# A change to a kernel

A Trainium2 kernel in Tile. Each change is traced through the code before it is run; then its result is given, and at the end why.

## The inputs

The reference program's inputs, by name, type and shape:

~~~text
x: float32 [8, 512, 512]
ctx_2048: float32 [8, 64, 512]
mask_BxS2_ik0: int32 [8, 64]
g_xattn: float32 [1]
g_ffn: float32 [1]
L0_xattn_Wq: float32 [512, 512]
L0_xattn_bq: float32 [512]
L0_xattn_Wk: float32 [512, 512]
L0_xattn_bk: float32 [512]
L0_xattn_Wv: float32 [512, 512]
L0_xattn_bv: float32 [512]
L0_xattn_Wo: float32 [512, 512]
L0_xattn_bo: float32 [512]
L0_xattn_ln_gamma: float32 [512]
L0_xattn_ln_beta: float32 [512]
L0_xattn_residual_scale: float32 []
L0_ffn_gate_w: float32 [2048, 512]
L0_ffn_gate_b: float32 [2048]
L0_ffn_val_w: float32 [2048, 512]
L0_ffn_val_b: float32 [2048]
L0_ffn_out_w: float32 [512, 2048]
L0_ffn_out_b: float32 [512]
~~~

## The kernel

This version passes the check below. Parts that the changes do not touch are left out, as marked.

~~~python
import math
from contextlib import ExitStack
import concourse.bass as bass
import concourse.tile as tile
from concourse import mybir
from concourse.masks import make_identity
from concourse._compat import with_exitstack
F32 = mybir.dt.float32
BF16 = mybir.dt.bfloat16
I32 = mybir.dt.int32
U8 = mybir.dt.uint8
AF = mybir.ActivationFunctionType
ALU = mybir.AluOpType
AX = mybir.AxisListType
P = 128
# ... lines 16 to 19 left out
MAGIC = 12582912.0
# ... lines 21 to 48 left out
):
    nc = tc.nc
    NT, D = x.shape
    T, B = mask.shape
    S = NT // B
    F = gate_w.shape[1]
    NH = 16
    HD = D // NH
    DC = D // P
    FC = F // P
    ST = S // P
    CT = B * T // P
    NW = 512
# ... lines 62 to 67 stand in the diff
    psum = ctx.enter_context(tc.tile_pool(name="psum", bufs=4, space=bass.MemoryType.PSUM))
    psum4 = ctx.enter_context(tc.tile_pool(name="psum4", bufs=4, space=bass.MemoryType.PSUM))
    dram = ctx.enter_context(tc.tile_pool(name="dram", bufs=2, space=bass.MemoryType.DRAM))
    def bank():
        return psum.tile([P, NW], F32, tag="bank", name="bank")
    def bcast(vec, dst):
        nc.sync.dma_start(out=dst, in_=vec.partition_broadcast(P))
    ident = const.tile([P, P], F32, name="ident")
    make_identity(nc, ident)
# ... lines 77 to 80 left out
    magic = const.tile([P, 1], F32, name="magic")
    nc.gpsimd.memset(magic, MAGIC)
    nmagic = const.tile([P, 1], F32, name="nmagic")
    nc.gpsimd.memset(nmagic, -MAGIC)
    kT = const.tile([P, DC, B * T], F32, name="kT")
# ... lines 86 to 88 left out
    cT_in = [work.tile([P, B * T], F32, tag="prob", name="cT_in", bufs=4) for _ in range(DC)]
# ... lines 90 to 97 left out
    xt = {}
    def load_x(b):
        for t in range(b * ST, (b + 1) * ST):
            xt[t] = xpool.tile([P, D], F32, tag="x", name="x", bufs=16)
            nc.sync.dma_start(out=xt[t], in_=x[t * P : (t + 1) * P, :])
    load_x(0)
    mask_i = const.tile([P, B], I32, name="mask_i")
# ... lines 105 to 117 left out
    bet_bc = const.tile([P, D], F32, name="bet_bc")
    bcast(ln_beta, bet_bc)
    bo_bc = const.tile([P, D], F32, name="bo_bc")
    ob_bc = const.tile([P, D], F32, name="ob_bc")
    esc = const.tile([P, B], F32, name="esc")
    esh = const.tile([P, B], F32, name="esh")
    attend_f = const.tile([P, B], F32, name="attend_f")
    most = const.tile([P, B], F32, name="most")
    def constants():
# ... lines 127 to 129 left out
        nc.vector.tensor_scalar(esh, attend_f, 50.0, -50.0, ALU.mult, ALU.add)
        nc.scalar.activation(tg, scal[:, 0:2], AF.Tanh)
        nc.vector.tensor_scalar(rs[:, 0:1], scal[:, 2:3], 0.0, RES_SCALE_MAX, ALU.max, ALU.min)
        nc.vector.tensor_tensor(rs[:, 1:2], rs[:, 0:1], rs[:, 0:1], ALU.mult)
        nc.vector.tensor_scalar(gam_bc, gam_bc, tg[:, 0:1], None, ALU.mult)
        nc.vector.tensor_scalar(bet_bc, bet_bc, tg[:, 0:1], None, ALU.mult)
    def sum_bounds():
        ps = bank()
        nc.tensor.matmul(ps[:, 0:B], ones, attend_f, start=True, stop=True)
        nc.vector.tensor_scalar(most, ps[:, 0:B], 0.5, 1e21, ALU.is_lt, ALU.mult)
        nc.vector.tensor_scalar(most, most, 1e9, None, ALU.add)
    tg = const.tile([P, 2], F32, name="tg")
    rs = const.tile([P, 2], F32, name="rs")
    mvall = const.tile([P, B * ST, 2], F32, name="mvall")
    ksum = const.tile([P, DC], F32, name="ksum")
    nok = const.tile([P, B], F32, name="nok")
    def rsqrt(dst, var, n=1):
        nc.vector.tensor_scalar(dst, var, EPS, None, ALU.add)
        nc.gpsimd.tensor_tensor(dst, dst, mhalf[:, :n], ALU.pow)
    st_ = {}
    def ln1_stats(b):
        mv = work.tile([P, ST, 2], F32, tag="ln1_mv", name="ln1_mv", bufs=2)
        for t in range(ST):
            st = work.tile([P, 6], F32, tag="ln1_st", name="ln1_st", bufs=2)
            nc.vector.bn_stats(st, xt[b * ST + t])
            nc.vector.bn_aggr(mv[:, t, :], st)
# ... lines 156 to 177 stand in the diff
        for c in range(DC):
            nc.tensor.matmul(
                ps, wq_sb[:, c, o * P : (o + 1) * P], hT[:, c, :],
                start=(c == 0), stop=(c == DC - 1),
            )
        qT = work.tile([P, S], F32, tag="qT", name="qT", bufs=DC)
        nc.scalar.activation(qT, ps, AF.Identity, bias=bq_sb[:, o : o + 1])
        st_[b, "qT", o] = qT
    def pair_up(b):
        src = vtok[(b % 2) * T : (b % 2 + 1) * T, b // 2, :].rearrange(
            "p (a e j r d) -> p e r a j d", e=2, j=2, r=2, d=HD
        )
        for q in range(2):
            dst = vx[b % 2][q * T : (q + 1) * T].rearrange("p (a e) j d -> p e a j d", e=2)
            for e in range(2):
                nc.gpsimd.tensor_copy(dst[:, e], src[:, e, q ^ e])
    def scores(b, a, pool, tag, prpool=work, prtag="prob"):
# ... lines 195 to 206 left out
        for ps in banks:
            pr = prpool.tile([P, S], F32, tag=prtag, name=prtag, bufs=4)
            nc.scalar.activation(
                pr, ps, AF.Exp, scale=esc[:, b : b + 1], bias=esh[:, b : b + 1]
# ... lines 211 to 213 left out
    def sums(b, a):
        banks = bank(), bank()
        for q, ps in enumerate(banks):
            for r, pr in enumerate(st_[b, "pr", a]):
                rows = slice(q * T, (q + 1) * T)
                nc.tensor.matmul(
                    ps[r * HD : (r + 1) * HD, :], ones[rows, :HD], pr[rows, :],
                    start=True, stop=True,
                )
        den = work.tile([P, 2, S], F32, tag="den", name="den", bufs=1)
        for q, ps in enumerate(banks):
            nc.scalar.copy(den[:, q, :], ps)
        rows = dram.tile([4, 2 * S], F32, tag="rows", name="rows")
        nc.sync.dma_start(out=rows, in_=den[0:P:HD].rearrange("r q n -> r (q n)"))
        dense = work.tile([P, S // 16], F32, tag="dense", name="dense", bufs=2)
        nc.sync.dma_start(out=dense, in_=rows.rearrange("r (c n) -> (r c) n", n=S // 16))
        st_[b, "dense", a] = dense
    def spread(b, a):
        if a == 0:
            st_[b, "rden"] = work.tile([P, 2, S // 16], F32, tag="rden", name="rden", bufs=2)
        rden = st_[b, "rden"][:, a, :]
        nc.vector.reciprocal(rden, st_[b, "dense", a])
        over = dram.tile([4, 2, S], F32, tag="over", name="over")
        nc.sync.dma_start(
            out=over.rearrange("r q s -> r (q s)").rearrange("r (c n) -> (r c) n", n=S // 16),
            in_=rden,
        )
        R = work.tile([P, 2, S], F32, tag="R", name="R", bufs=1)
        for r in range(4):
            nc.sync.dma_start(
                out=R[r * HD : (r + 1) * HD], in_=over[r].partition_broadcast(HD)
            )
        st_[b, "R", a] = R
    def values(b, a):
        prs, R = st_[b, "pr", a], st_[b, "R", a]
        banks = bank(), bank()
        for e in range(2):
            for r in range(4):
                q = r % 2 ^ e
                rows = slice(q * T, (q + 1) * T)
                nc.tensor.matmul(
                    banks[q][r * HD : (r + 1) * HD, :],
                    vx[b % 2][rows, 2 * a + e, r // 2, :], prs[r][rows, :],
                    start=True, stop=True,
                )
        for q, ps in enumerate(banks):
            cT = work.tile([P, S], F32, tag="cT", name="cT", bufs=DC)
            nc.vector.tensor_tensor(cT, ps, R[:, q, :], ALU.mult)
            st_[b, "cT", 2 * a + q] = cT
    def check_sums(b):
        r = st_[b, "rden"].rearrange("p a n -> p (a n)")
        ok = work.tile([P, 2 * S // 16], F32, tag="ok", name="ok", bufs=1)
        nc.vector.tensor_scalar(ok, r, most[:, b : b + 1], None, ALU.is_le)
        nc.vector.scalar_tensor_tensor(
            ok, r, 2e-22, ok, ALU.is_ge, ALU.mult, accum_out=nok[:, b : b + 1]
        )
    def project_out(b, t):
        mv = mvall[:, b * ST + t, :]
        ps = bank()
        for c in range(DC):
            nc.tensor.matmul(
                ps, st_[b, "cT", c][:, t * P : (t + 1) * P], wo_sb[:, c, :],
                start=(c == 0), stop=(c == DC - 1),
            )
        if t == 0:
            st_[b, "d"] = work.tile([P, ST, D], F32, tag="d", name="d")
        d = st_[b, "d"][:, t, :]
        nc.vector.tensor_tensor(d, ps, bo_bc, ALU.add)
        st = work.tile([P, 6], F32, tag="lnd_st", name="lnd_st", bufs=2)
        nc.vector.bn_stats(st, d)
        nc.vector.bn_aggr(mv, st)
        nc.vector.scalar_tensor_tensor(d, d, mv[:, 0:1], gam_bc, ALU.subtract, ALU.mult)
    def add_delta(b):
        a = work.tile([P, ST], F32, tag="lnd_a", name="lnd_a", bufs=2)
        nc.vector.tensor_scalar(
            a, mvall[:, b * ST : (b + 1) * ST, 1], rs[:, 1:2], None, ALU.mult
        )
        rsqrt(a, a, ST)
        nc.vector.tensor_scalar(a, a, rs[:, 0:1], None, ALU.mult)
        for t in range(ST):
            xs = xt[b * ST + t]
            nc.vector.scalar_tensor_tensor(
                xs, st_[b, "d"][:, t, :], a[:, t : t + 1], xs, ALU.mult, ALU.add
            )
    def verdict():
        chk = work.tile([P, 4], F32, tag="chk", name="chk")
        ok = work.tile([P, B], F32, tag="chk_n", name="chk_n")
        nc.vector.tensor_scalar(ok, nok, DC * 16 - 0.5, None, ALU.is_gt)
        nc.vector.tensor_reduce(chk[:, 0:1], ok, AX.X, ALU.min)
        for i, t in enumerate((mvall.rearrange("p t s -> p (t s)"), ksum)):
            fin = work.tile([P, t.shape[1]], F32, tag=f"fin{i}", name=f"fin{i}")
            nc.vector.tensor_scalar(fin, t, 0.0, 0.0, ALU.mult, ALU.is_equal)
            nc.vector.tensor_reduce(chk[:, i + 1 : i + 2], fin, AX.X, ALU.min)
        nc.vector.tensor_reduce(chk[:, 3:4], chk[:, 0:3], AX.X, ALU.add)
        nc.vector.tensor_scalar(chk[:, 3:4], chk[:, 3:4], 2.5, None, ALU.is_lt)
        ps = bank()
        nc.tensor.matmul(ps[:, 0:1], ones, chk[:, 3:4], start=True, stop=True)
        nc.vector.tensor_copy(bad, ps[:, 0:1])
    FP8 = mybir.dt.float8e4
    weights = {}
    gw = const.tile([P, 3], F32, name="gw")
    unit = const.tile([P, 3], F32, name="unit")
    for name, chunks in (("gate", DC), ("val", DC), ("out", FC)):
        weights[name] = const.tile([P, chunks, F * DC // chunks], FP8, name=f"{name}_tern")
    def ternary_load(name, w, chunks):
        per = chunks // DC
        part = []
        for q in range(DC):
            raw = stage.tile([P, F], F32, tag="wraw", name="wraw", bufs=DC)
# ... lines 323 to 326 left out
            part.append(raw)
        acc = stage.tile([P, DC], F32, tag="acc", name="acc", bufs=2)
        half = stage.tile([P, 3], F32, tag="half", name="half", bufs=2)
        st_[name] = part, half, acc
    def magnitude(name, q):
        part, _, acc = st_[name]
        junk = stage.tile([P, F], FP8, tag="junk", name="junk")
        nc.scalar.activation(
            junk, part[q], AF.Abs, accum_out=acc[:, q : q + 1], saturate=False
        )
    def mean(i, name):
        _, half, acc = st_[name]
        tot = stage.tile([P, 1], F32, tag="tot", name="tot", bufs=2)
        nc.vector.tensor_reduce(tot, acc, AX.X, ALU.add)
        ps = bank()
        nc.tensor.matmul(ps[:, 0:1], ones, tot, start=True, stop=True)
        g = gw[:, i : i + 1]
        nc.vector.tensor_scalar(g, ps[:, 0:1], 1.0 / (F * D), 1e-5, ALU.mult, ALU.max)
        nc.vector.tensor_scalar(half[:, 0:1], g, 0.5, None, ALU.mult)
        nc.vector.tensor_scalar(half[:, 1:2], g, -0.5, None, ALU.mult)
        nc.vector.reciprocal(half[:, 2:3], g)
    def ternary(name, q, rounded):
        part, half, _ = st_[name]
        flat = weights[name].rearrange("p c n -> p (c n)").rearrange("p (q m) -> p q m", q=DC)
        if rounded:
            w = part[q]
            nc.scalar.activation(w, w, AF.Identity, scale=half[:, 2:3], bias=magic)
            nc.scalar.activation(flat[:, q, :], w, AF.Sign, bias=nmagic, saturate=False)
            return
        neg = stage.tile([P, F], BF16, tag="wneg", name="wneg")
        nc.vector.tensor_scalar(neg, part[q], half[:, 1:2], None, ALU.is_lt)
        nc.vector.scalar_tensor_tensor(
            flat[:, q, :], part[q], half[:, 0:1], neg, ALU.is_gt, ALU.subtract, saturate=False
        )
    brow = const.tile([4 * ROWS, 2, NW], BF16, name="brow")
    def bias_load():
        bt = stage.tile([P, 2 * NW], F32, tag="bt", name="bt")
        nc.sync.dma_start(out=bt, in_=gv_rows)
        st_["bt"] = bt
    def bias_rows():
        bt = st_["bt"]
        rg = stage.tile([P, 1], F32, tag="rg", name="rg")
        m3 = stage.tile([P, 3], F32, tag="m3", name="m3")
        for r in range(4):
            rows = slice(r * ROWS, (r + 1) * ROWS)
            nc.vector.reciprocal(rg[rows, :], gw[rows, r % 2 : r % 2 + 1])
        for i in range(3):
            nc.vector.tensor_reduce(
                m3[:, i : i + 1],
                ident.rearrange("p (r k) -> p r k", k=ROWS)[:, :, i : i + 7 : 3],
                AX.XY, ALU.add,
# ... lines 378 to 380 left out
        for i in range(3):
            bp = stage.tile([P, 2 * NW], BF16, tag="wneg", name="bp")
            nc.vector.tensor_copy(bp, bt)
            if i < 2:
                nc.vector.tensor_tensor(bt, bt, bp, ALU.subtract)
            if i == 0:
                nc.vector.tensor_scalar(flat, bp, m3[:, 0:1], None, ALU.mult)
            else:
                nc.vector.scalar_tensor_tensor(
                    flat, bp, m3[:, i : i + 1], flat, ALU.mult, ALU.add
                )
    u = const.tile([P, ST, P], BF16, name="u")
    nc.gpsimd.memset(u, 0.0)
# ... lines 394 to 425 stand in the diff
        ub = fp.tile([P, ST, 3], BF16, tag="ub", name="ub", bufs=2)
        ur = fp.tile([P, ST], F32, tag="ur", name="ur", bufs=2)
        nc.vector.tensor_copy(ub[:, :, 0], s)
        nc.vector.tensor_tensor(ur, s, ub[:, :, 0], ALU.subtract)
        nc.vector.tensor_copy(ub[:, :, 1], ur)
        nc.vector.tensor_tensor(ub[:, :, 2], ur, ub[:, :, 1], ALU.subtract)
        for r in range(4):
            nc.gpsimd.tensor_copy(
                u[:, :, r * ROWS : r * ROWS + 9].rearrange("p g (j i) -> p g j i", i=3),
                ub.unsqueeze(3).to_broadcast([P, ST, 3, 3]),
# ... lines 436 to 445 stand in the diff
        nc.sync.dma_start_transpose(out=xqT, in_=xq)
        st_[b, "xqT", i] = xqT
        st_[b, "h", i] = None
    def ffn_mid(b, i, jj):
        xqT, sgv, uT = st_[b, "xqT", i], *st_[b, "in"][1:]
        if jj == 0:
            st_[b, "h", i] = fp.tile([P, F], F32, tag="h", name="h", bufs=2)
        h = st_[b, "h", i]
        four = [psum4.tile([P, NW], F32, tag="four", name="four") for _ in range(4)]
        for r, ps in enumerate(four):
            rows = slice(r * ROWS, (r + 1) * ROWS)
            nc.tensor.matmul(ps, uT[rows, i, :], brow[rows, jj, :], start=True, stop=False)
        for r, ps in enumerate(four):
            cols = slice((2 * jj + r // 2) * NW, (2 * jj + r // 2 + 1) * NW)
            w = weights["val" if r % 2 else "gate"]
# ... lines 461 to 464 left out
        for k in range(2):
            cols = slice((2 * jj + k) * NW, (2 * jj + k + 1) * NW)
            gate = fp.tile([P, NW], F32, tag="gate", name="gate", bufs=3)
            nc.scalar.activation(gate, four[2 * k], AF.Silu, scale=sgv[:, 0, i : i + 1])
            nc.vector.scalar_tensor_tensor(
                h[:, cols], four[2 * k + 1], sgv[:, 1, i : i + 1], gate, ALU.mult, ALU.mult
            )
    def ffn_quant(b, i):
        h = st_[b, "h", i]
        gx = fp.tile([P, 1], F32, tag="h_g", name="h_g", bufs=4)
        nc.vector.tensor_reduce(gx, h, AX.X, ALU.max, apply_absolute_value=True)
        nc.vector.tensor_scalar(gx, gx, 1e-5, 1.0 / QMAX, ALU.max, ALU.mult)
        s = fp.tile([P, 1], F32, tag="h_s", name="h_s", bufs=4)
# ... lines 478 to 483 stand in the diff
            nc.scalar.activation(h[:, cols], h[:, cols], AF.Identity, scale=s, bias=magic)
            nc.vector.tensor_scalar(hq, h[:, cols], MAGIC, None, ALU.subtract)
# ... lines 486 to 492 stand in the diff
        for c in range(FC):
            hqT = st_[b, "hqT", i, c // (FC // 2)]
            nc.tensor.matmul(
                ps, hqT[:, c % (FC // 2), :], weights["out"][:, c, :],
                start=(c == 0), stop=(c == FC - 1),
            )
        o = fp.tile([P, D], F32, tag="o", name="o", bufs=2)
        nc.vector.scalar_tensor_tensor(o, ps, st_[b, "so", i], xt[t], ALU.mult, ALU.add)
        nc.sync.dma_start(out=out[t * P : (t + 1) * P, :], in_=o)
    staging, fp = ExitStack(), None
    stage = staging.enter_context(tc.tile_pool(name="stage", bufs=1, side="right"))
    ternary_load("gate", gate_w, DC)
# ... lines 505 to 507 left out
    bcast(out_b, ob_bc)
    ln1_stats(0)
    kbanks = [bank() for _ in range(DC)]
    for c in range(DC):
        for o in range(DC):
            nc.tensor.matmul(
                kbanks[o], wk_sb[c][:, o * P : (o + 1) * P], cT_in[c],
                start=(c == 0), stop=(c == DC - 1),
            )
    for o in range(DC):
        nc.scalar.activation(
            kT[:, o, :], kbanks[o], AF.Identity, bias=bk_sb[:, o : o + 1],
# ... lines 520 to 527 stand in the diff
            nc.tensor.matmul(
                ps, cT_in[c][:, t * P : (t + 1) * P], wv_sb[:, c, :],
                start=(c == 0), stop=(c == DC - 1),
            )
        nc.vector.tensor_tensor(vtok[:, t, :], ps, bv_bc, ALU.add)
        magnitude("gate", t)
    for r in range(4):
        src = wo.rearrange("(c g p) n -> g p c n", g=4, p=HD)[r]
        dst = wo_sb[r * HD : (r + 1) * HD]
        if r % 2 == 0:
            nc.sync.dma_start(out=dst, in_=src)
            continue
        for q in range(2):
# ... lines 541 to 710 stand in the diff
    tc: tile.TileContext,
    x: bass.AP,
    cx: bass.AP,
    mask: bass.AP,
    g_xattn: bass.AP,
    g_ffn: bass.AP,
# ... lines 717 to 734 left out
):
    nc = tc.nc
    NT, D = x.shape
    T, B = mask.shape
    S = NT // B
    F = gate_b.shape[0]
    NH = 16
    HD = D // NH
    DC = D // P
    FC = F // P
    ST = S // P
    NTILE = NT // P
    CT = B * T // P
    NW = 512
# ... lines 749 to 751 left out
    const = ctx.enter_context(tc.tile_pool(name="const", bufs=1))
# ... lines 753 to 755 left out
    def bank(dtype=F32):
        return psum.tile([P, NW if dtype == F32 else 2 * NW], dtype, tag="bank", name="bank")
    def bcast(vec, dst):
        nc.sync.dma_start(out=dst, in_=vec.partition_broadcast(P))
    ident = const.tile([P, P], F32, name="ident")
    make_identity(nc, ident)
    ident16 = const.tile([P, P], BF16, name="ident16")
    nc.vector.tensor_copy(ident16, ident)
# ... lines 764 to 768 left out
    xt = [
        x_lo.tile([P, D], F32, tag=f"x{i}", name=f"x{i}") for i in range(N_LO * ST)
    ]
    def load_x(b):
        for t in range(b * ST, (b + 1) * ST):
            nc.sync.dma_start(out=xt[t], in_=x[t * P : (t + 1) * P, :])
    def rsqrt(dst, var, n=1):
        nc.vector.tensor_scalar(dst, var, EPS, None, ALU.add)
        nc.gpsimd.tensor_tensor(dst, dst, mhalf[:, :n], ALU.pow)
    def nan_to_num(dst, src, pool):
        neg = pool.tile([P, D], F32, tag="clean_neg", name="clean_neg")
        fin = pool.tile([P, D], U8, tag="clean_fin", name="clean_fin")
        nc.vector.tensor_scalar(dst, src, FLT_MAX, LIM, ALU.is_gt, ALU.mult)
        nc.vector.tensor_scalar(neg, src, -FLT_MAX, -LIM, ALU.is_lt, ALU.mult)
        nc.vector.tensor_tensor(dst, dst, neg, ALU.add)
        nc.vector.tensor_scalar(fin, src, 0.0, 0.0, ALU.mult, ALU.is_equal)
        nc.vector.copy_predicated(dst, fin, src)
    attn = ExitStack()
    apool = attn.enter_context(tc.tile_pool(name="apool", bufs=1))
    work = attn.enter_context(tc.tile_pool(name="work", bufs=1))
    kT = apool.tile([P, DC, B * T], F32, name="kT")
# ... lines 790 to 809 left out
    mask_i = apool.tile([P, B], I32, name="mask_i")
# ... lines 811 to 823 left out
    bet_bc = apool.tile([P, D], F32, name="bet_bc")
    bcast(ln_beta, bet_bc)
    wo_sb = apool.tile([P, DC, D], F32, name="wo_sb")
    nc.sync.dma_start(out=wo_sb, in_=wo.rearrange("(c p) o -> p c o", p=P))
    hi = apool.tile([P, B], F32, name="hi")
    nc.vector.tensor_copy(hi, mask_i)
    nc.vector.tensor_scalar(hi, hi, 0.5, 2.0 * bound, ALU.is_gt, ALU.mult)
    nc.vector.tensor_scalar(hi, hi, -bound, None, ALU.add)
    tg = const.tile([P, 2], F32, name="tg")
    nc.scalar.activation(tg, scal[:, 0:2], AF.Tanh)
# ... lines 834 to 836 left out
    nc.vector.tensor_scalar(gam_bc, gam_bc, tg[:, 0:1], None, ALU.mult)
    nc.vector.tensor_scalar(bet_bc, bet_bc, tg[:, 0:1], None, ALU.mult)
    def layernorm_stats(src, tag):
        st = work.tile([P, 6], F32, tag=f"{tag}_st", name=f"{tag}_st", bufs=2)
        nc.vector.bn_stats(st, src)
        mv = work.tile([P, 2], F32, tag=f"{tag}_mv", name=f"{tag}_mv", bufs=6)
        nc.vector.bn_aggr(mv, st)
        return mv
    def ln1(b):
        hT = work.tile([P, DC, S], F32, tag="T8", name="hT")
        for t in range(ST):
            src = xt[b * ST + t]
            mv = layernorm_stats(src, "ln1")
            rstd = work.tile([P, 1], F32, tag="ln1_r", name="ln1_r", bufs=4)
            rsqrt(rstd, mv[:, 1:2])
            hs = work.tile([P, D], F32, tag="hs", name="hs", bufs=2)
            nc.vector.tensor_scalar(hs, src, mv[:, 0:1], rstd, ALU.subtract, ALU.mult)
            nc.gpsimd.tensor_tensor(src, src, bet_bc, ALU.add)
            ps = bank()
            for c in range(DC):
                nc.tensor.transpose(ps[:, c * P : (c + 1) * P], hs[:, c * P : (c + 1) * P], ident)
            nc.scalar.copy(
                hT[:, :, t * P : (t + 1) * P], ps.rearrange("p (c t) -> p c t", c=DC)
            )
        return hT
    def queries(hT):
        qT = work.tile([P, DC, S], F32, tag="qT", name="qT")
        for o in range(DC):
            ps = bank()
            for c in range(DC):
                nc.tensor.matmul(
                    ps, wq_sb[:, c, o * P : (o + 1) * P], hT[:, c, :],
                    start=(c == 0), stop=(c == DC - 1),
                )
            raw = work.tile([P, S], F32, tag="raw", name="q_raw", bufs=2)
            nc.scalar.activation(raw, ps, AF.Identity, bias=bq_sb[:, o : o + 1])
            nan_to_num(qT[:, o, :], raw, work)
        return qT
    def pair_up(b):
        for h in range(P // HD):
            rows = slice(h * HD, (h + 1) * HD)
            nc.gpsimd.tensor_copy(
                kp[rows, :, (h % 2) * T : (h % 2 + 1) * T], kT[rows, :, b * T : (b + 1) * T]
            )
        src = vtok[(b % 2) * T : (b % 2 + 1) * T, b // 2, :].rearrange(
            "p (n h d) -> p n h d", h=2, d=HD
        )
        for hh in range(2):
            nc.scalar.copy(vp[hh * T : (hh + 1) * T, :, hh, 0:HD], src[:, :, hh, :])
    def attend(b, qT):
        ctok = work.tile([P, ST, D], F32, tag="ctok", name="ctok")
        for o in range(DC):
            pr = work.tile([P, 2, S], F32, tag="prob", name="prob", bufs=2)
            for j in range(2):
                rows = slice(j * 2 * HD, (j + 1) * 2 * HD)
                ps = bank()
# ... lines 893 to 895 left out
                nc.scalar.activation(pr[:, j, :], sc, AF.Exp, scale=rsqrt_hd)
            for half in range(2):
                ps = bank()
                pc = ps[:, : 4 * 2 * (HD + 1)].rearrange("p (t n d) -> p t n d", t=2, d=HD + 1)
                for i in range(2):
                    t = half * 2 + i
# ... lines 902 to 910 left out
                nc.vector.tensor_tensor(
                    ctok[:, half * 2 : half * 2 + 2, o * P : (o + 1) * P].rearrange(
# ... lines 913 to 919 left out
    def ctx_T(ctok):
        cT = work.tile([P, DC, S], F32, tag="T8", name="cT")
        for t in range(ST):
            ps = bank()
            for c in range(DC):
                nc.tensor.transpose(
                    ps[:, c * P : (c + 1) * P], ctok[:, t, c * P : (c + 1) * P], ident
                )
            nc.scalar.copy(
# ... lines 929 to 931 left out
    def project_out(b, cT):
        for t in range(ST):
            ps = bank()
# ... lines 935 to 940 left out
            nc.vector.tensor_tensor(raw, ps, bo_bc, ALU.add)
            d = work.tile([P, D], F32, tag="d", name="d", bufs=2)
            nan_to_num(d, raw, work)
            mv = layernorm_stats(d, "lnd")
            a = work.tile([P, 1], F32, tag="lnd_a", name="lnd_a", bufs=4)
            nc.vector.tensor_scalar(a, mv[:, 1:2], rs[:, 1:2], None, ALU.mult)
            rsqrt(a, a)
            nc.vector.tensor_scalar(a, a, rs[:, 0:1], None, ALU.mult)
            nc.vector.scalar_tensor_tensor(d, d, mv[:, 0:1], gam_bc, ALU.subtract, ALU.mult)
            xs = xt[b * ST + t]
            nc.vector.scalar_tensor_tensor(xs, d, a, xs, ALU.mult, ALU.add)
    weights = {}
    gw = const.tile([P, 3], F32, name="gw")
    def ternary(i, name, w, chunks):
# ... lines 955 to 958 left out
        part = []
        acc = stage.tile([P, DC], F32, tag="acc", name="acc", bufs=2)
        for q in range(DC):
            raw = stage.tile([P, F], F32, tag="wraw", name="wraw", bufs=DC)
# ... lines 963 to 967 left out
            part.append(raw)
        tot = stage.tile([P, 1], F32, tag="tot", name="tot", bufs=2)
        nc.vector.tensor_reduce(tot, acc, AX.X, ALU.add)
        ps = bank()
        nc.tensor.matmul(ps[:, 0:1], ones, tot, start=True, stop=True)
        g = gw[:, i : i + 1]
        nc.vector.tensor_scalar(g, ps[:, 0:1], 1.0 / (F * D), 1e-5, ALU.mult, ALU.max)
        half = stage.tile([P, 2], F32, tag="half", name="half", bufs=2)
        nc.vector.tensor_scalar(half[:, 0:1], g, 0.5, None, ALU.mult)
        nc.vector.tensor_scalar(half[:, 1:2], g, -0.5, None, ALU.mult)
        for q in range(DC):
            neg = stage.tile([P, F], BF16, tag="wneg", name="wneg", bufs=1)
            nc.vector.tensor_scalar(neg, part[q], half[:, 1:2], None, ALU.is_lt)
            nc.vector.scalar_tensor_tensor(
                flat[:, q, :], part[q], half[:, 0:1], neg, ALU.is_gt, ALU.subtract
# ... lines 983 to 986 left out
    cT = work.tile([P, DC, B * T], F32, tag="T8", name="cxT")
    for c in range(CT):
        ps = bank()
        for i in range(DC):
            nc.tensor.transpose(ps[:, i * P : (i + 1) * P], cat[:, c, i * P : (i + 1) * P], ident)
        nc.scalar.copy(cT[:, :, c * P : (c + 1) * P], ps.rearrange("p (i t) -> p i t", i=DC))
    for o in range(DC):
        ps = bank()
# ... lines 995 to 1000 left out
        nc.scalar.activation(raw, ps, AF.Identity, bias=bk_sb[:, o : o + 1])
        nan_to_num(kT[:, o, :], raw, work)
    for t in range(CT):
        ps = bank()
# ... lines 1005 to 1010 left out
        nc.vector.tensor_tensor(raw, ps, bv_bc, ALU.add)
# ... lines 1012 to 1014 left out
    stage = staging.enter_context(tc.tile_pool(name="stage", bufs=1, side="right"))
    for b in range(B):
        if b == N_LO - 1:
            staging.close()
            x_hi = ctx.enter_context(tc.tile_pool(name="x_hi", bufs=1, side="right"))
            for i in range(N_LO * ST, NTILE):
                xt.append(x_hi.tile([P, D], F32, tag=f"x{i}", name=f"x{i}"))
        if b + 1 < B:
            load_x(b + 1)
        if b == 0:
            hT = ln1(0)
        pair_up(b)
        qT = queries(hT)
        if b == 0:
            ternary(0, "gate", gate_w, DC)
        ctok = attend(b, qT)
        if b == 0:
            ternary(1, "val", val_w, DC)
        cT = ctx_T(ctok)
        project_out(b, cT)
        if b == 1:
            ternary(2, "out", out_w, FC)
        if b + 1 < B:
            hT = ln1(b + 1)
    attn.close()
    fp = ctx.enter_context(tc.tile_pool(name="fp", bufs=1))
# ... lines 1041 to 1044 left out
    ob_bc = fp.tile([P, D], F32, name="ob_bc")
    bcast(out_b, ob_bc)
    nc.vector.tensor_scalar(ob_bc, ob_bc, tg[:, 1:2], None, ALU.mult)
    unit = fp.tile([P, 3], F32, name="unit")
    nc.vector.tensor_scalar(unit, gw, 1.0 / QMAX, None, ALU.mult)
    nc.vector.tensor_scalar(unit[:, 2:3], unit[:, 2:3], tg[:, 1:2], None, ALU.mult)
    wg, wv_t, wo_t = weights["gate"], weights["val"], weights["out"]
    def scale_of(src, tag):
        gx = fp.tile([P, 1], F32, tag=f"{tag}_g", name=f"{tag}_g", bufs=4)
        nc.vector.tensor_reduce(gx, src, AX.X, ALU.max, apply_absolute_value=True)
# ... lines 1055 to 1059 left out
    def ffn_in(t):
        xs = xt[t]
        st = fp.tile([P, 6], F32, tag="ln2_st", name="ln2_st", bufs=2)
        nc.vector.bn_stats(st, xs)
        mv = fp.tile([P, 2], F32, tag="ln2_mv", name="ln2_mv", bufs=2)
        nc.vector.bn_aggr(mv, st)
        rstd = fp.tile([P, 1], F32, tag="ln2_r", name="ln2_r", bufs=2)
        rsqrt(rstd, mv[:, 1:2])
        h2 = fp.tile([P, D], F32, tag="h2", name="h2", bufs=2)
        nc.vector.tensor_scalar(h2, xs, mv[:, 0:1], rstd, ALU.subtract, ALU.mult)
        nc.gpsimd.tensor_tensor(xs, xs, ob_bc, ALU.add)
        gx, s = scale_of(h2, "x")
        sgv = fp.tile([P, 2], F32, tag="sgv", name="sgv", bufs=4)
# ... lines 1073 to 1076 left out
        ps = bank(BF16)
# ... lines 1078 to 1082 left out
    def ffn_mid(xqT, sgv):
        h = fp.tile([P, F], F32, tag="h", name="h", bufs=3)
        for j in range(F // NW):
# ... lines 1086 to 1096 left out
            val = fp.tile([P, NW], F32, tag="val", name="val", bufs=4)
# ... lines 1098 to 1101 left out
        gx, s = scale_of(h, "h")
        so = fp.tile([P, 1], F32, tag="so", name="so", bufs=4)
# ... lines 1104 to 1108 left out
    def ffn_out(t, hq, so):
# ... lines 1110 to 1121 left out
        ps = bank()
# ... lines 1123 to 1128 left out
    last = None
    for t in range(NTILE):
        mid = ffn_mid(*ready)
# ... lines 1132 to 1135 left out
        last = (t, *mid)
# ... lines 1137 to 1141 left out
):
    nc = tc.nc
    with tc.tile_pool(name="flag", bufs=1) as flag:
# ... lines 1145 to 1154 left out
):
# ... lines 1156 to 1159 left out
    B, S, D = x.shape
# ... lines 1161 to 1210 left out
~~~

## The check

Each version is built for the chip and then run in the instruction-level simulator with its race detector on. The run must end, and the outputs must be finite and agree with the reference within bounds. A version can fail by a data race, a semaphore race, a deadlock, NaN or inf, wrong values, a read of memory that it has not written, or a refusal by the build. The simulator fills memory that was never written with NaN and refuses most reads of bytes that still belong to an earlier tile. Tile gives a tile its slot at its first write; tiles of one tag take their slots in the order in which the code first writes them, while other ready work may be reordered; a deadlock over slots is found when the kernel is built. The race detector takes semaphore waits and drains, with what follows from them, as order. Queue order serves between TensorE's matmuls and transposes, except in the row-tile case below; on another engine it does not order a compute instruction's write after an earlier compute instruction's read, whatever the distance. It also counts as data races, when nothing orders them, two engines on one PSUM bank and 32-partition quadrant, reads included; two matmuls from different row tiles of one tiling mode into one bank and quadrant; and two Pool instructions in which different Q7 cores both read or both write the same 16 partitions, the cores being counted from each operand's start partition. A wait on an engine's compute instruction covers its earlier compute instructions. Most reads of SBUF or PSUM bytes last written under another tensor's name are refused, padding included.

## Change 1, to the kernel above

~~~diff
--- before.py
+++ after.py
@@ -62,6 +62,19 @@
     ROWS = 32
     rsqrt_hd = 1.0 / max(math.sqrt(HD), 1e-8)
     assert D == NW and HD == 32 and T == 64 and DC == 4 and ST == 4 and F == 4 * NW
+    def in_order(first):
+        last = {}
+        for ins in list(nc.cur_bb.bb.instructions)[first:]:
+            if ins.engine in last:
+                tc.add_manual_dep(
+                    ins, last[ins.engine],
+                    mybir.DependencyInfo(
+                        mybir.DependencyClass.NoSync, mybir.DependencyReason.DATA
+                    ),
+                    reason="in order",
+                )
+            last[ins.engine] = ins.name
+    first = len(nc.cur_bb.bb.instructions)
     const = ctx.enter_context(tc.tile_pool(name="const", bufs=1))
     xpool = ctx.enter_context(tc.tile_pool(name="xpool", bufs=1))
     work = ctx.enter_context(tc.tile_pool(name="work", bufs=1))
@@ -156,22 +169,27 @@
         rstd = work.tile([P, ST], F32, tag="ln1_r", name="ln1_r", bufs=2)
         rsqrt(rstd, mv[:, :, 1], ST)
         st_[b, "ln1"] = mv, rstd
-    def ln1(b, t):
+    def ln1(b, *ts):
         mv, rstd = st_[b, "ln1"]
-        if t == 0:
+        for t in ts:
+            src = xt[b * ST + t]
+            hs = work.tile([P, D], F32, tag="hs", name="hs", bufs=2)
+            nc.vector.tensor_scalar(
+                hs, src, mv[:, t, 0:1], rstd[:, t : t + 1], ALU.subtract, ALU.mult
+            )
+            nc.gpsimd.tensor_tensor(src, src, bet_bc, ALU.add)
+            st_[b, "hs", t] = hs
+    def ln1_turn(b, *ts):
+        if 0 in ts:
             st_[b, "hT"] = work.tile([P, DC, S], F32, tag="hT", name="hT")
-        src = xt[b * ST + t]
-        hs = work.tile([P, D], F32, tag="hs", name="hs", bufs=2)
-        nc.vector.tensor_scalar(
-            hs, src, mv[:, t, 0:1], rstd[:, t : t + 1], ALU.subtract, ALU.mult
-        )
-        nc.gpsimd.tensor_tensor(src, src, bet_bc, ALU.add)
-        ps = bank()
-        for c in range(DC):
-            nc.tensor.transpose(ps[:, c * P : (c + 1) * P], hs[:, c * P : (c + 1) * P], ident)
-        nc.scalar.copy(
-            st_[b, "hT"][:, :, t * P : (t + 1) * P], ps.rearrange("p (c t) -> p c t", c=DC)
-        )
+        for t in ts:
+            hs = st_[b, "hs", t]
+            ps = bank()
+            for c in range(DC):
+                nc.tensor.transpose(ps[:, c * P : (c + 1) * P], hs[:, c * P : (c + 1) * P], ident)
+            nc.scalar.copy(
+                st_[b, "hT"][:, :, t * P : (t + 1) * P], ps.rearrange("p (c t) -> p c t", c=DC)
+            )
     def queries(b, o):
         hT = st_[b, "hT"]
         ps = bank()
@@ -394,32 +412,39 @@
     def ffn_stats(b, step):
         if step == 0:
             mv = fp.tile([P, ST, 2], F32, tag="ln2_mv", name="ln2_mv", bufs=2)
-            for i in range(ST):
+            rstd = fp.tile([P, ST], F32, tag="ln2_r", name="ln2_r", bufs=2)
+            nm = fp.tile([P, ST], F32, tag="ln2_n", name="ln2_n", bufs=2)
+            gx = fp.tile([P, ST], F32, tag="x_g", name="x_g", bufs=2)
+            st_[b, "ln2"] = mv, rstd, nm, gx
+        mv, rstd, nm, gx = st_[b, "ln2"]
+        if step < 2:
+            for i in range(2 * step, 2 * step + 2):
                 st = fp.tile([P, 6], F32, tag="ln2_st", name="ln2_st", bufs=2)
                 nc.vector.bn_stats(st, xt[b * ST + i])
                 nc.vector.bn_aggr(mv[:, i, :], st)
-            rstd = fp.tile([P, ST], F32, tag="ln2_r", name="ln2_r", bufs=2)
-            rsqrt(rstd, mv[:, :, 1], ST)
-            gx = fp.tile([P, ST], F32, tag="x_g", name="x_g", bufs=2)
-            st_[b, "ln2"] = mv, rstd, gx
+            if step:
+                nc.vector.tensor_scalar(nm, mv[:, :, 0], -1.0, None, ALU.mult)
+                rsqrt(rstd, mv[:, :, 1], ST)
             return
-        mv, rstd, gx = st_[b, "ln2"]
-        if step < 3:
-            for i in range(2 * step - 2, 2 * step):
+        if step == 2:
+            for i in range(ST):
                 xs = xt[b * ST + i]
                 h2 = fp.tile([P, D], F32, tag="h2", name="h2", bufs=ST)
-                nc.vector.tensor_scalar(
-                    h2, xs, mv[:, i, 0:1], rstd[:, i : i + 1], ALU.subtract, ALU.mult
-                )
+                nc.scalar.activation(h2, xs, AF.Identity, bias=nm[:, i : i + 1])
                 nc.gpsimd.tensor_tensor(xs, xs, ob_bc, ALU.add)
-                nc.vector.tensor_reduce(
-                    gx[:, i : i + 1], h2, AX.X, ALU.max, apply_absolute_value=True
-                )
                 st_[b, "h2", i] = h2
             return
+        if step < 5:
+            for i in range(2 * step - 6, 2 * step - 4):
+                nc.vector.tensor_reduce(
+                    gx[:, i : i + 1], st_[b, "h2", i], AX.X, ALU.max, apply_absolute_value=True
+                )
+            return
+        nc.vector.tensor_tensor(gx, gx, rstd, ALU.mult)
         nc.vector.tensor_scalar(gx, gx, 1e-5, 1.0 / QMAX, ALU.max, ALU.mult)
         s = fp.tile([P, ST], F32, tag="x_s", name="x_s", bufs=2)
         nc.vector.reciprocal(s, gx)
+        nc.vector.tensor_tensor(rstd, rstd, s, ALU.mult)
         sgv = fp.tile([P, 2, ST], F32, tag="sgv", name="sgv", bufs=2)
         for i in range(2):
             nc.vector.tensor_scalar(sgv[:, i, :], gx, unit[:, i : i + 1], None, ALU.mult)
@@ -436,10 +461,10 @@
             )
         uT = fp.tile([P, ST, P], BF16, tag="uT", name="uT", bufs=2)
         nc.sync.dma_start_transpose(out=uT, in_=u.rearrange("p g k -> p (g k)"))
-        st_[b, "in"] = s, sgv, uT
+        st_[b, "in"] = rstd, sgv, uT
     def ffn_in(b, i):
         h2, s = st_[b, "h2", i], st_[b, "in"][0]
-        nc.vector.tensor_scalar(h2, h2, s[:, i : i + 1], MAGIC, ALU.mult, ALU.add)
+        nc.scalar.activation(h2, h2, AF.Identity, scale=s[:, i : i + 1], bias=magic)
         xq = fp.tile([P, D], BF16, tag="xq", name="xq", bufs=2)
         nc.vector.tensor_scalar(xq, h2, MAGIC, None, ALU.subtract)
         xqT = fp.tile([P, DC, P], BF16, tag="xqT", name="xqT", bufs=2)
@@ -478,6 +503,10 @@
         nc.vector.reciprocal(s, gx)
         so = fp.tile([P, 1], F32, tag="so", name="so", bufs=4)
         nc.gpsimd.tensor_tensor(so, gx, unit[:, 2:3], ALU.mult)
+        st_[b, "so", i] = so
+        st_[b, "h_s", i] = s
+    def ffn_quant2(b, i):
+        h, s = st_[b, "h", i], st_[b, "h_s", i]
         for half in range(2):
             cols = slice(half * F // 2, (half + 1) * F // 2)
             hq = fp.tile([P, F // 2], BF16, tag="hq", name="hq", bufs=2)
@@ -486,7 +515,6 @@
             hqT = fp.tile([P, FC // 2, P], BF16, tag="hqT", name="hqT", bufs=2)
             nc.sync.dma_start_transpose(out=hqT, in_=hq)
             st_[b, "hqT", i, half] = hqT
-        st_[b, "so", i] = so
     def ffn_out(b, i):
         t = b * ST + i
         ps = bank()
@@ -520,8 +548,9 @@
             accum_out=ksum[:, o : o + 1],
         )
     constants()
-    for t in range(ST):
-        ln1(0, t)
+    for t in range(0, ST, 2):
+        ln1(0, t, t + 1)
+        ln1_turn(0, t, t + 1)
     for t in range(CT):
         ps = bank()
         for c in range(DC):
@@ -541,170 +570,235 @@
             nc.sync.dma_start(out=dst[:, q::2, :], in_=src[:, 1 - q :: 2, :])
     pair_up(0)
     queries(0, 0)
+    queries(0, 1)
     mean(0, "gate")
-    for o in range(DC):
-        ternary("gate", o, o % 2 == 1)
-        if o:
-            queries(0, o)
+    ternary("gate", 0, False)
+    queries(0, 2)
+    ternary("gate", 1, True)
+    ternary("gate", 2, False)
+    queries(0, 3)
     ternary_load("val", val_w, DC)
     tiles = [(f, i) for f in range(B) for i in range(ST)]
-    done = {"in": 0, "mid": 0, "out": 0}
+    done = {"in": 0, "mid": 0, "max": 0, "quant": 0, "out": 0}
+    def take(name, part):
+        if done[name] < len(tiles):
+            part(*tiles[done[name]])
+            done[name] += 1
     def tile_in():
-        if done["in"] < len(tiles):
-            ffn_in(*tiles[done["in"]])
-            done["in"] += 1
+        take("in", ffn_in)
     def tile_mid(half):
-        n = tiles[done["mid"]]
-        ffn_mid(*n, half)
-        if half:
-            ffn_quant(*n)
-            done["mid"] += 1
+        ffn_mid(*tiles[done["mid"]], half)
+        done["mid"] += half
+    def tile_max():
+        take("max", ffn_quant)
+    def tile_quant():
+        take("quant", ffn_quant2)
     def tile_out():
-        if done["out"] < done["mid"]:
-            ffn_out(*tiles[done["out"]])
-            done["out"] += 1
-    def next_ln1(b):
-        if b + 1 < B:
-            for t in range(ST):
-                ln1(b + 1, t)
-    def next_query(b, o):
-        if b + 1 < B:
-            queries(b + 1, o)
+        if done["out"] < done["quant"]:
+            take("out", ffn_out)
+    def ln1_of(b, *ts):
+        if b < B:
+            ln1(b, *ts)
+    def turn_of(b, *ts):
+        if b < B:
+            ln1_turn(b, *ts)
+    def query(b, o):
+        if b < B:
+            queries(b, o)
     def attend_first():
         ln1_stats(1)
+        ln1(1, 0, 1)
         scores(0, 0, psum4, "four")
+        ternary("gate", 3, True)
+        ln1_turn(1, 0, 1)
+        ln1(1, 2, 3)
+        sums(0, 0)
+        ln1_turn(1, 2, 3)
+        scores(0, 1, psum4, "four", stage, "prob2")
+        query(1, 0)
         magnitude("val", 0)
         magnitude("val", 1)
-        next_ln1(0)
-        sums(0, 0)
-        scores(0, 1, psum4, "four", stage, "prob2")
-        next_query(0, 0)
-        magnitude("val", 2)
-        magnitude("val", 3)
         spread(0, 0)
         sums(0, 1)
-        next_query(0, 1)
+        query(1, 1)
+        magnitude("val", 2)
+        query(1, 2)
+        magnitude("val", 3)
+        spread(0, 1)
+        values(0, 0)
+        query(1, 3)
         mean(1, "val")
         ternary("val", 0, False)
         ternary("val", 1, True)
-        spread(0, 1)
-        next_query(0, 2)
+        values(0, 1)
         ternary("val", 2, False)
         ternary("val", 3, True)
         ternary_load("out", out_w, FC)
         load_x(2)
-        values(0, 0)
-        next_query(0, 3)
-        values(0, 1)
-        bias_rows()
+        pair_up(1)
         for t in range(ST):
             project_out(0, t)
             magnitude("out", t)
         sum_bounds()
         check_sums(0)
         ln1_stats(2)
+        ln1(2, 0, 1)
         add_delta(0)
-    def last_weights():
-        mean(2, "out")
-        for t in range(ST):
-            ternary("out", t, t % 2 == 1)
-        nc.vector.tensor_scalar(ob_bc, ob_bc, tg[:, 1:2], None, ALU.mult)
-        nc.vector.tensor_copy(unit, gw)
-        nc.vector.tensor_scalar(unit[:, 2:3], unit[:, 2:3], tg[:, 1:2], None, ALU.mult)
+    def last_weights(step):
+        if step == 0:
+            mean(2, "out")
+            bias_rows()
+        if step == 1:
+            ternary("out", 0, False)
+            ternary("out", 1, True)
+        if step == 2:
+            ternary("out", 2, False)
+            ternary("out", 3, True)
+            nc.vector.tensor_scalar(ob_bc, ob_bc, tg[:, 1:2], None, ALU.mult)
+            nc.vector.tensor_copy(unit, gw)
+            nc.vector.tensor_scalar(unit[:, 2:3], unit[:, 2:3], tg[:, 1:2], None, ALU.mult)
     def attend_second(b):
         nonlocal fp
         scores(b, 0, psum4, "four")
-        next_ln1(b)
+        ln1_turn(b + 1, 0, 1)
+        ln1(b + 1, 2, 3)
         sums(b, 0)
-        next_query(b, 0)
-        last_weights()
+        ln1_turn(b + 1, 2, 3)
+        query(b + 1, 0)
+        last_weights(0)
+        scores(b, 1, psum4, "four", stage, "prob2")
+        query(b + 1, 1)
+        spread(b, 0)
+        sums(b, 1)
+        last_weights(1)
+        query(b + 1, 2)
+        values(b, 0)
+        spread(b, 1)
+        query(b + 1, 3)
+        last_weights(2)
+        values(b, 1)
         staging.close()
         fp = ctx.enter_context(tc.tile_pool(name="fp", bufs=1, side="right"))
         load_x(b + 2)
-        ffn_stats(b - 1, 0)
-        spread(b, 0)
-        next_query(b, 1)
-        values(b, 0)
-        ffn_stats(b - 1, 1)
-        scores(b, 1, psum4, "four")
-        ffn_stats(b - 1, 2)
-        next_query(b, 2)
-        sums(b, 1)
-        ffn_stats(b - 1, 3)
-        next_query(b, 3)
-        spread(b, 1)
-        tile_in()
-        tile_in()
-        ln1_stats(b + 2)
-        tile_mid(0)
-        values(b, 1)
+        for step in range(6):
+            ffn_stats(b - 1, step)
+        pair_up(b + 1)
         project_out(b, 0)
-        tile_mid(1)
         tile_in()
         project_out(b, 1)
+        tile_in()
         tile_mid(0)
         project_out(b, 2)
         tile_mid(1)
-        tile_out()
+        tile_max()
         project_out(b, 3)
+        tile_mid(0)
+        tile_quant()
+        ln1_stats(b + 2)
+        ln1_of(b + 2, 0, 1)
     def attend(b):
         scores(b, 0, psum, "bank")
-        tile_mid(0)
-        sums(b, 0)
+        add_delta(b - 1)
+        if b == 2:
+            turn_of(b + 1, 0, 1)
+            tile_mid(1)
+            tile_out()
+            tile_max()
+            ln1_of(b + 1, 2, 3)
+            sums(b, 0)
+            tile_in()
+            tile_mid(0)
+            tile_quant()
+        else:
+            tile_mid(0)
+            turn_of(b + 1, 0, 1)
+            sums(b, 0)
+            ln1_of(b + 1, 2, 3)
+        tile_in()
         tile_out()
         ffn_stats(b - 1, 0)
+        tile_mid(1)
+        ffn_stats(b - 1, 1)
+        turn_of(b + 1, 2, 3)
+        tile_max()
+        query(b + 1, 0)
         spread(b, 0)
-        tile_mid(1)
-        next_ln1(b)
-        tile_in()
-        next_query(b, 0)
+        ffn_stats(b - 1, 2)
+        tile_quant()
         tile_mid(0)
-        ffn_stats(b - 1, 1)
-        next_query(b, 1)
+        ffn_stats(b - 1, 3)
+        query(b + 1, 1)
+        ffn_stats(b - 1, 4)
+        ffn_stats(b - 1, 5)
         values(b, 0)
         tile_mid(1)
-        ffn_stats(b - 1, 2)
+        tile_in()
         scores(b, 1, psum, "bank")
+        tile_max()
         tile_out()
-        ffn_stats(b - 1, 3)
+        tile_quant()
+        tile_mid(0)
+        sums(b, 1)
+        query(b + 1, 2)
         tile_in()
+        tile_mid(1)
+        tile_max()
+        tile_out()
         if b + 2 < B:
             load_x(b + 2)
+        spread(b, 1)
+        tile_quant()
+        values(b, 1)
         tile_mid(0)
-        sums(b, 1)
-        next_query(b, 2)
-        spread(b, 1)
+        query(b + 1, 3)
+        tile_in()
         tile_mid(1)
-        tile_in()
-        next_query(b, 3)
+        if b + 1 < B:
+            pair_up(b + 1)
+        project_out(b, 0)
+        tile_max()
         tile_out()
+        tile_quant()
+        project_out(b, 1)
         if b + 2 < B:
             ln1_stats(b + 2)
-        values(b, 1)
+        project_out(b, 2)
+        check_sums(b)
+        project_out(b, 3)
+        ln1_of(b + 2, 0, 1)
+    attend_first()
+    attend_second(1)
+    for b in range(2, B):
+        attend(b)
+    tile_mid(0)
+    add_delta(B - 1)
+    tile_in()
+    tile_out()
+    ffn_stats(B - 1, 0)
+    ffn_stats(B - 1, 1)
+    tile_mid(1)
+    ffn_stats(B - 1, 2)
+    tile_max()
+    verdict()
+    tile_mid(0)
+    ffn_stats(B - 1, 3)
+    tile_quant()
+    ffn_stats(B - 1, 4)
+    ffn_stats(B - 1, 5)
+    tile_in()
+    tile_out()
+    tile_mid(1)
+    tile_max()
+    while done["mid"] < len(tiles):
         tile_mid(0)
-        project_out(b, 0)
-        tile_mid(1)
-        tile_in()
-        project_out(b, 1)
-        project_out(b, 2)
-        tile_out()
-        project_out(b, 3)
-    attend_first()
-    for b in range(1, B):
-        pair_up(b)
-        (attend if b > 1 else attend_second)(b)
-        check_sums(b)
-        add_delta(b)
-    verdict()
-    for n in range(len(tiles) - done["mid"]):
-        tile_mid(0)
-        for step in ((0, 1), (2, 3), (), (), (), ())[n]:
-            ffn_stats(B - 1, step)
+        tile_quant()
         tile_in()
         tile_out()
         tile_mid(1)
-    while done["out"] < len(tiles):
-        tile_out()
+        tile_max()
+    tile_quant()
+    tile_out()
+    in_order(first)
 @with_exitstack
 def general_path(
     ctx: ExitStack,
~~~

### Trace

1. The hunks, in order.
 - Lines 62-67: adds `in_order(first)`, which chains each instruction to the previous one of its engine by a NoSync edge.
 - Lines 156-177: splits `ln1` into `ln1(b, *ts)` (tag `hs`, bufs=2, and the `bet_bc` add) and `ln1_turn` (tag `hT`, one `bank` per t).
 - Lines 394-425 and 436-445: `ffn_stats` goes from 4 to 6 steps. New tag `ln2_n`; `h2` becomes a ScalarE centring, `gx` is multiplied by `rstd`, and `st_[b, "in"]` now carries `rstd`. `ffn_in` scales on ScalarE.
 - Lines 478-492: `ffn_quant` is split, and `ffn_quant2` takes `hq` and `hqT`.
 - Line 520 on: two `ln1` tiles, then two turns.
 - Lines 541-710: counters `max` and `quant` are added; `attend_first`, `attend_second`, `attend` and the tail are rewritten. `last_weights` gets three steps. `check_sums`, `add_delta` and `pair_up` leave the main loop for the bodies.

2. `in_order`. `tc.add_manual_dep(ins, last[ins.engine], ...)` makes each instruction follow its predecessor on that engine. Could a slot wait then close a cycle? Only if a tile's first write waits for an access, read or write, that itself stands behind that write. The rotating tags are therefore run by hand below.

3. `hs`, 2 slots. The sequence is `ln1(1,0,1)`, `ln1_turn(1,0,1)`, `ln1(1,2,3)`, `ln1_turn(1,2,3)`, `ln1(2,0,1)`, then in `attend_second` turn (2,0,1), `ln1(2,2,3)`, turn (2,2,3), and finally `ln1_of(3,0,1)`. Each pair is read before the next pair is written. `hT` has one slot: hT(2) starts after `query(1,3)` in `attend_first`, and hT(3) after `query(2,3)` in `attend_second`. Both tags close.

4. `wraw`, 4 slots. `ternary_load("val", ...)` is issued before `ternary("gate", 3, True)`, so the fourth val tile waits for a later reader. Does that reader stand behind the load? It is a ScalarE pair, preceded by the exps of `scores(0, 0, ...)`, which need `qT` and `kT`, both made earlier. The next printed SyncE transfer, in `sums(0, 0)`, comes after it. The load's issuing queue is in left-out lines 323-326; nothing printed puts it on ScalarE, and no cycle is shown.

5. `R`, 1 slot. In `attend_first`, `spread(0, 1)` precedes `values(0, 0)`, so SyncE's write of the second R waits for VectorE's multiply. That multiply follows `nc.vector.reciprocal(rden, ...)`, whose `dense` was loaded earlier, and needs nothing from SyncE behind the R transfer. It proceeds. In `attend_second` and `attend`, `values(b, 0)` precedes `spread(b, 1)`.

6. FFN counters. `sgv` and `kT` shapes with CT equal to DC (`magnitude("gate", t)` over CT) give B = 8 and 32 tiles. `attend_second` ends at in=2, mid=1 with tile 1 half done, max=1, quant=1, out=0.
 In `attend(2)`: mid 2, out 1, max 2, in 3, first half of tile 2 (its `h` slot was tile 0's, already quantised), quant 2, in 4, out 2, mid 3, max 3, quant 3, and so on to out 4 before `load_x(4)`. That load reuses batch 0's `x` slots, so all four readers precede it. The body ends at in=7, mid=6, quant=6, out=5.
 `attend(3)` opens with tile 6's first half, in=8, out=6, then quant 7. `hqT` has two slots, one tile's worth; out n always precedes quant n+1. `xqT` tile 7 takes tile 5's slot, whose mid is done.
 After `attend(7)`: in=27, mid=26, out=25. The tail brings mid to 28; four loop trips reach mid=32, quant=31, out=31, and the last two calls finish 32. No deadlock appears.

7. `h2`, 4 slots. `ffn_stats(1, 2)` follows in=4 and `ffn_stats(2, 2)` follows in=8, so every old h2 has been consumed. `nm` is written at step 1 and read at step 2. The max of |x - mean| times `rstd` equals the former max, and `rstd * s` then scales the centred value. The Trainium skill's ScalarE page gives ACTIVATE as `func(scale * in + bias)` with per-partition pointer operands, so the new operands are legal.

8. Stage pool. `prob2` probabilities of `scores(1, 1, ...)` are read by `sums(1,1)` and `values(1,1)`, both before `staging.close()`. `last_weights(0..2)` and `bias_rows` also precede it. `vx[0]` is rewritten by `pair_up(2)` after `values(0,*)`. `d` of batch 1 starts after `add_delta(0)`, and that of batch 2 after `add_delta(1)` at the head of `attend(2)`. These close.

9. Calls removed from the main loop. The old loop ran, for b in 1..7, `pair_up(b)`, the body, `check_sums(b)`, `add_delta(b)`. Who takes each over?
 `pair_up`: 1 in `attend_first`, 2 in `attend_second`, 3..7 in `attend(2..6)`. Complete.
 `add_delta`: 0 in `attend_first`, 1..6 at the start of `attend(2..7)`, 7 in the tail. Complete.
 `check_sums`: 0 in `attend_first`, and `check_sums(b)` in `attend` for 2..7. The printed body of `attend_second`, from `scores(b, 0, psum4, "four")` to `ln1_of(b + 2, 0, 1)`, has no such call. Batch 1 has none.

10. What the gap leaves. `check_sums(b)` is the printed writer of `nok`, through `accum_out=nok[:, b : b + 1]`. The tile is created by `nok = const.tile([P, B], F32, name="nok")` with no memset beside it. So columns 0 and 2..7 are written and column 1 is not. `verdict` then runs `nc.vector.tensor_scalar(ok, nok, DC * 16 - 0.5, None, ALU.is_gt)` over all B columns. Four bytes per partition of that operand were never written, on every schedule. No left-out region naturally writes `nok`, and the printed unchanged calls do not touch its column 1.

11. Could it surface otherwise? The NaN in column 1 compares to false, so `ok` holds 0 and `chk` stays finite; the value would steer `bad`, not put NaN in an output. The read itself is what the check refuses, and it precedes any use of `bad`.

12. Weighing. Slot order, pool closing and the reworked arithmetic hold on the printed lines, with the left-out `wraw` queue the only loose end for a build deadlock. The certain fault is the unwritten `nok[:, 1:2]` read in `verdict`. The forecast is a failure by a read of memory never written.

Verdict before the run: it reads memory that it has not written, or goes out of bounds (chance of passing: 6 in 100).

### Result

The version read memory that it had not written, or went out of bounds.

~~~text
RuntimeError: Attempt to read data for sbuf tensor nok_148 (id: 47) accessed memory that's partially uninitialized
~~~

## Trying a fix

Step 10, with the missing call found in step 9, already has this fault: `nok_148` is the `nok` tile, and "partially uninitialized" is its column 1, for which `attend_second(1)` has no `check_sums(b)`. A repair supplies that call after both `spread` calls and before `verdict`; a memset would lose batch 1's verdict.

~~~diff
--- before.py
+++ after.py
@@ -695,4 +695,5 @@
         tile_mid(0)
         tile_quant()
+        check_sums(b)
         ln1_stats(b + 2)
         ln1_of(b + 2, 0, 1)
~~~

With the call, all eight columns of `nok` are written before `verdict`. Both halves of batch 1's `rden` and the `most` tile come from earlier VectorE instructions, and batch 3's `rden`, which takes that slot, comes later in the same order. Tag `ok` exists already, so no pool grows. The remaining risk is a fault hidden by the stopped run: the end of the tail, or a race in the new interleaving of Pool and PSUM work. A pass is likelier than not. Chance of passing: 80 in 100.

The patched version passed the check.

The run confirms that the missing column was the only fault the check finds in this version; the patched version was not run on a chip. The patch cures the fault: batch 1's sums are tested again, and nothing is quieted or given up, since the call only adds VectorE work on operands that earlier VectorE instructions wrote. No other printed place needs the same call.

## Why change 1 failed

The deciding rule is the stated check's: memory that was never written is filled with NaN, and most reads of it fail, this VectorE read of `nok` among them. Before the change one loop called `check_sums(b)` after every body from b = 1, so no body could miss its column.

A chip would be harmed too (not run): leftover SBUF bytes would decide that column of the verdict. Whether an output then goes wrong depends on what follows `bad`, in left-out lines.

The trace in hindsight. The forecast was right. Steps 9 and 10 decided it, by listing the owner of each call taken out of the loop. Step 4 left the queue of the `wraw` load open. The failing version was built and ran as far as this read, so no build deadlock stood there; the patched version, which adds only the one call, passed with the same sequence of other calls.

To carry over. When a per-batch call moves from a common loop into several bodies, list for every batch which body makes it, and compare the columns written with the columns that a later whole-tile read takes.
